# Decayed linear attention with rotary embedding, then routed mixture-of-experts feed-forward

A Trainium2 kernel in raw Bass, and a series of changes to it. Each change is traced through the code, then its result is given.

Every engine runs a loop over two halves of the batch, and each half has three phases: normalisation, routing and decay terms; attention over 8 groups of heads and 2 rows; and a feed-forward part over 18 slices and 2 row blocks. SP loads the weights in pieces into the two slots of `stage`; the scalar engine writes each piece's high part, gpsimd subtracts to get the low part, and the tensor engine's `mm3` adds three products into PSUM. The sums gather in `acc`, which is loaded from `x` at the start of a half and stored to `out` at its end. Counting semaphores, some given a starting count by SP, order the engines inside a phase. `end_phase` drains the four compute engines and joins them on `phase`.

## The inputs

The reference program's inputs, by name, type and shape:

~~~text
L0_attn_hidden_states: float32 [4, 512, 512]
L0_attn_Wq: float32 [4096, 512]
L0_attn_Wk: float32 [1024, 512]
L0_attn_Wv: float32 [1024, 512]
L0_attn_Wo: float32 [512, 4096]
L0_attn_Wg: float32 [4096, 512]
L0_attn_Win: float32 [32, 512]
L0_attn_dt_bias: float32 [32]
L0_attn_A_log_bias: float32 [32]
L0_attn_gnorm_w: float32 [128]
L0_ffn_router_w: float32 [512, 16]
L0_ffn_router_b: float32 [16]
L0_ffn_router_bias: float32 [16]
L0_ffn_ew1: float32 [16, 512, 128]
L0_ffn_eb1: float32 [16, 128]
L0_ffn_ew2: float32 [16, 512, 128]
L0_ffn_eb2: float32 [16, 128]
L0_ffn_ew3: float32 [16, 128, 512]
L0_ffn_eb3: float32 [16, 512]
L0_ffn_sw1: float32 [512, 256]
L0_ffn_sb1: float32 [256]
L0_ffn_sw2: float32 [512, 256]
L0_ffn_sb2: float32 [256]
L0_ffn_sw3: float32 [256, 512]
L0_ffn_sb3: float32 [512]
~~~

## The kernel

This version passes the check below. Parts that the changes do not touch are left out, as marked.

~~~python
from contextlib import ExitStack
import numpy as np
import concourse.bass as bass
from concourse import mybir
F32 = mybir.dt.float32
F32R = mybir.dt.float32r
ALU = mybir.AluOpType
ACT = mybir.ActivationFunctionType
AX = mybir.AxisListType
P = 128
HID = 512
KC = HID // P
H, KV, D = 32, 8, 128
HG = H // KV
B, L = 4, 512
NCH = L // P
HALVES = 2
ROWS = B // HALVES
NT = ROWS * NCH
TOK = NT * P
E, GROUPS = 16, 4
EG = E // GROUPS
SLICES = E + 2
RMS_EPS = 1e-5
LN_EPS = 1e-5
MASKED = -1e30
LW = H + E
STEPS = KV * ROWS
ATT_PIECES = 6 + 14 * KV
FFN_PIECES = 4 * (SLICES + 1)
HALF_PIECES = ATT_PIECES + FFN_PIECES
PW = 3 * 512 // 4
BLOCKS = ROWS * SLICES
CONSTS = 16
CONST_DMAS = 9
def build(nc, x, wq, wg, wkv, wo, wlog, dtb, alog, gnw, rb, rbias, w123, b1, b2, b3, cos, sin, gdram, out):
    ctx = ExitStack()
    with ctx:
        def sb(name, shape, dt=F32):
            return ctx.enter_context(nc.sbuf_tensor(name, shape, dt))
        def pb(name):
            return ctx.enter_context(nc.psum_tensor(name, [P, 512], F32))
# ... lines 43 to 118 left out
        def small(i):
            o = NT * LW + i * NH8
            return gflat[:, o:o + NH8].rearrange("p (t n) -> p t n", t=NT)
# ... lines 122 to 127 left out
        def route(o, n):
            return rflat[:, KC * LW + o:KC * LW + o + NT * n].rearrange("p (t n) -> p t n", t=NT)
# ... lines 130 to 134 left out
        PJ = [pb("PJ0"), pb("PJ1")]
        SC, TR, YI, YE, CS, OU = [pb(n) for n in ("SC", "TR", "YI", "YE", "CS", "OU")]
        STEP_N = {}
        def step_sem(name, n):
            s_ = ctx.enter_context(nc.semaphore(name))
            STEP_N[name] = (s_, n)
            return s_
        def sem(name):
            return ctx.enter_context(nc.semaphore(name))
        per_step = dict(
            proj=10, tr=2, score=4, cstate=3, yinter=3, yintra=4, ssq=4, oproj=4,
            vraw=1, ropehi=5, vhi=1, knhi=1, dec=4, expg=3, vwhi=3, whi=4, sthi=3, tanh=4, ysq=4, ssqc=4,
            rsln=1, rms=1, zhi=4,
            coef=1, roperd=5, rope=5, knlo=1, wsc=4, wlo=4, vwlo=3, stt=3, stlo=3, yt=3, y=4, gated=4, u=4, z=4, accd=4,
            ropelo=5, vlo=1, gmask=4, zlo=4,
        )
        LAGGED = {"oproj", "rsln", "rms", "zhi", "z", "accd", "zlo"}
        S = {k: sem("s_" + k) for k in per_step}
        const_in = sem("const_in")
        const_made = sem("const_made")
        passed = sem("passed")
        phase = sem("phase")
        x_in = [sem("x_in0"), sem("x_in1")]
        out_done = sem("out_done")
        wl_in = sem("wl_in")
        stg = [sem("stg0"), sem("stg1")]
        wscaled = sem("wscaled")
        wsplit_hi = sem("wsplit_hi")
        wsplit_lo = sem("wsplit_lo")
        gb_in = [sem("gb_in0"), sem("gb_in1")]
        g_out = sem("g_out")
        dseq = sem("dve_chain")
        aseq = sem("act_chain")
        ln_stats = sem("ln_stats")
        ln_std = sem("ln_std")
        xt_made = sem("xt_made")
# ... lines 171 to 198 left out
        def value(name, s, half, k):
            n = per_step[name]
            if name in LAGGED:
                s = s + half
            return n * (s + 1) + k
        class At:
            def __init__(self, eng, s, half):
                self.eng, self.s, self.half = eng, s, half
            def wait(self, name, k):
                self.put(S[name], value(name, self.s, self.half, k))
            def before(self, name, k):
                self.put(S[name], value(name, self.s, self.half, k - per_step[name]))
            def put(self, semaphore, count):
                if self.eng is nc.sync:
                    hold(self.eng, semaphore, count)
                else:
                    self.eng.wait_ge(semaphore, count)
        def piece_base(half):
            return half * HALF_PIECES
        NPH = 3
        def hold(eng, semaphore, count):
            eng.wait_ge(semaphore, count)
            eng.sem_inc(passed, 1)
        def end_phase(eng, half, k):
            eng.drain().then_inc(phase, 1)
            hold(eng, phase, half * (4 * NPH) + 4 * (k + 1))
        def wkvflat(t, j):
            return t[:, 2 * j:2 * j + 2, :].rearrange("p a b -> p (a b)")
        HH, HL = [vwh, sth], [vwl, stl]
        FW = [(wqfh, wqfl), (wgfh, wgfl)]
        def z_lo(pool, at, c):
            at.wait("zhi", c + 1)
            nc.gpsimd.tensor_tensor(zl[:], yb[:, c, :], zh[:].bitcast(F32), ALU.subtract).then_inc(S["zlo"], 1)
        block = ctx.enter_context(nc.Block())
        @block.sync
        def _(sp):
            for name, n in per_step.items():
                sp.sem_inc(S[name], n)
            sp.sem_inc(wsplit_lo, 2)
            sp.sem_inc(f_mul, 2)
            sp.sem_inc(f_lo, 1)
            sp.sem_inc(f_acc, 4)
            for dst, src in ((cosb[:], cos), (sinb[:], sin), (dtbb[:], dtb.partition_broadcast(P)),
                             (nA[:], alog.partition_broadcast(P)), (rbb[:], rb.partition_broadcast(P)),
                             (rbiasb[:], rbias.partition_broadcast(P)), (gn[:], gnw), (b1t[:], b1), (b2t[:], b2)):
                sp.dma_start(dst, src).then_inc(const_in, 16)
            def piece(half, n, src):
                hold(sp, wsplit_lo, piece_base(half) + n[0] + 1)
                sp.dma_start(stage[:, n[1], 0:src.shape[-1]], src).then_inc(stg[n[1]], 16)
            with sp.Fori(0, HALVES) as half:
                hold(sp, out_done, half * 32)
                xv = x[bass.ds(half, 1), :, :, :].rearrange("o t p n -> p (o t) n")
                for j in range(2):
                    sp.dma_start(acc[:, 4 * j:4 * j + 4, :], xv[:, 4 * j:4 * j + 4, :]).then_inc(x_in[j], 16)
                hold(sp, phase, half * (4 * NPH))
                sp.wait_ge(const_made, CONSTS)
                sp.dma_start(wlraw, wlog).then_inc(wl_in, 16)
                sp.dma_start(b3t, b3).then_inc(b3_in, 16)
                for j in range(2):
                    piece(half, (j, j % 2), wkv[0, j])
                for j in range(4):
                    piece(half, (2 + j, j % 2), wq[0, j])
                for a in range(2):
                    hold(sp, gt_copied, half * 2 + a + 1)
                    for t in range(4):
                        sp.dma_start(gdram[bass.ds(half, 1), :, 4 * a + t, :].rearrange("o h i -> (o h) i"),
                                     gT[t * H:(t + 1) * H, a, :]).then_inc(g_out, 16)
                hold(sp, g_out, (half + 1) * (16 * 8))
                hold(sp, phase, half * (4 * NPH) + 4)
                with sp.Fori(0, KV) as kv:
                    kvn = (kv + 1) % KV
                    for b in range(ROWS):
                        s = half * STEPS + kv * ROWS + b
                        at = At(sp, s, half)
                        def gload(c):
                            if c < 2:
                                at.before("expg", c + 2)
                                at.before("gmask", c + 3)
                            elif c == 2:
                                at.wait("gmask", 1)
                            else:
                                at.wait("expg", 1)
                                at.wait("gmask", 2)
                            src = gdram[bass.ds(half, 1), bass.ds(kv * HG, HG), b * NCH + c, :]
                            src = src.rearrange("o h i -> (o h) i").partition_broadcast(P)
                            sp.dma_start(gbc[:, c % 2, :].rearrange("p (h i) -> p h i", h=HG), src).then_inc(
                                gb_in[c % 2], 16)
                        def att_piece(j, src):
                            piece(half, (6 + kv * 14 + j, j % 2), src)
                        def row(w, k, j):
                            return w[bass.ds(k, 1), j].rearrange("o p n -> (o p) n")
# ... lines 290 to 306 left out
                            att_piece(8, row(wkv, kvn, 0))
                            att_piece(9, row(wkv, kvn, 1))
                            att_piece(10, row(wq, kvn, 0))
                            att_piece(11, row(wq, kvn, 1))
                            gload(3)
                            att_piece(12, row(wq, kvn, 2))
                            att_piece(13, row(wq, kvn, 3))
                def ffn_pieces(e, n0):
                    for i in range(4):
                        piece(half, (ATT_PIECES + n0 + i, i % 2),
                              w123[bass.ds(e, 1), :, i * PW:(i + 1) * PW].rearrange("o p n -> (o p) n"))
                ffn_pieces(0, 0)
                with sp.Fori(0, SLICES // 2) as ep:
                    for j in range(2):
                        ffn_pieces((ep * 2 + j + 1) % SLICES, ep * 8 + 4 * j + 4)
                hold(sp, phase, half * (4 * NPH) + 12)
                ov = out[bass.ds(half, 1), :, :, :].rearrange("o t p n -> p (o t) n")
                for j in range(2):
                    sp.dma_start(ov[:, 4 * j:4 * j + 4, :], acc[:, 4 * j:4 * j + 4, :]).then_inc(out_done, 16)
            sp.wait_ge(out_done, HALVES * 32)
        @block.gpsimd
        def _(pool):
            g = nc.gpsimd
            made = [0]
            def link(ins):
                made[0] += 1
                ins.then_inc(const_made, 1)
                pool.wait_ge(const_made, made[0])
            for t, v in ((ones, 1.0), (ident, 0.0), (upper, 1.0), (amask, 0.0), (before, 1.0), (lneps, LN_EPS),
                         (rmseps, RMS_EPS), (one, 1.0), (gate18, 1.0), (rs, 1.0)):
                link(g.memset(t[:], v))
            for t in (woh, wol):
                link(g.memset(t[:].bitcast(F32), 0.0))
            link(g.affine_select(out=ident[:], in_=ident[:], compare_op=ALU.not_equal, fill=1.0, base=0,
                                 pattern=[[-1, P]], channel_multiplier=1))
# ... lines 342 to 347 left out
            def split_lo(half, n, hi_out, lo_out):
                pool.wait_ge(wsplit_hi, piece_base(half) + n[0] + 1)
                g.tensor_tensor(lo_out, stage[:, n[1], 0:lo_out.shape[-1]], hi_out.bitcast(F32), ALU.subtract).then_inc(wsplit_lo, 1)
            with pool.Fori(0, HALVES) as half:
# ... lines 352 to 360 left out
                        def w_lo(j, hi_out, lo_out):
                            split_lo(half, (6 + kv * 14 + j, j % 2), hi_out, lo_out)
                        def gmasked(c):
                            pool.wait_ge(gb_in[c % 2], (s * 2 + c // 2 + 1) * 16)
                            if c < 2:
                                at.before("wlo", c + 3)
                            else:
                                at.wait("wlo", c - 1)
                            g.tensor_tensor(gm[:, c % 2, :].rearrange("p (h i) -> p h i", h=HG),
                                            gbc[:, c % 2, :].rearrange("p (h i) -> p h i", h=HG),
                                            amask[:].unsqueeze(1).broadcast_to([P, HG, P]),
                                            ALU.add).then_inc(S["gmask"], 1)
                        def rope_lo(i, hi, lo):
                            at.wait("ropehi", i + 1)
                            g.tensor_tensor(lo, t2[:, (5 * b + i) % 2, :], hi.bitcast(F32),
                                            ALU.subtract).then_inc(S["ropelo"], 1)
# ... lines 377 to 402 left out
                def ffn_lo(j, n0):
                    for i in range(4):
                        o = slice(i * PW, (i + 1) * PW)
                        split_lo(half, (ATT_PIECES + n0 + i, i % 2), FW[j][0][:, o], FW[j][1][:, o])
                ffn_lo(0, 0)
                with pool.Fori(0, SLICES // 2) as ep:
                    for j in range(2):
                        for blk in range(2):
                            f = half * BLOCKS + ep * 4 + 2 * j + blk
                            pool.wait_ge(f_hi, f + 1)
                            g.tensor_tensor(HL[blk][:], gm[:, blk, :], HH[blk][:].bitcast(F32),
                                            ALU.subtract).then_inc(f_lo, 1)
                            if blk == 0:
                                ffn_lo(1 - j, ep * 8 + 4 * j + 4)
                end_phase(pool, half, 2)
        @block.scalar
        def _(act):
            a = nc.scalar
            def split_hi(half, n, hi_out, scale=None):
                act.wait_ge(stg[n[1]], ((piece_base(half) + n[0] - n[1]) // 2 + 1) * 16)
                if scale is not None:
                    src = stage[:, n[1], 0:hi_out.shape[-1]]
                    a.activation(src, src, ACT.Copy, scale=scale[0]).then_inc(wscaled, 1)
                    act.wait_ge(wscaled, scale[1])
                a.activation(hi_out, stage[:, n[1], 0:hi_out.shape[-1]], ACT.Copy).then_inc(wsplit_hi, 1)
            act.wait_ge(const_in, 16 * CONST_DMAS)
            act.wait_ge(const_made, CONSTS)
            a.activation(gn[:], gn[:], ACT.Copy, scale=0.5).then_inc(aseq, 1)
            a.activation(b1t[:], b1t[:], ACT.Copy, scale=0.5).then_inc(aseq, 1)
            a.activation(nA[:], nA[:], ACT.Exp).then_inc(aseq, 1)
            act.wait_ge(aseq, 3)
            with act.Fori(0, HALVES) as half:
                act.wait_ge(wl_in, (half + 1) * 16)
                a.activation(wlh, wlraw, ACT.Copy).then_inc(wl_hi, 1)
                act.wait_ge(ln_stats, half + 1)
                a.activation(rstd[:], mv[:, :, 1], ACT.Sqrt, bias=lneps[:, 0:1]).then_inc(ln_std, 1)
                for t in range(NT):
                    act.wait_ge(xt_tr, half * NT + t + 1)
                    a.activation(xnh[:, :, t * P:(t + 1) * P], PJ[t % 2][:].rearrange("p (k n) -> p k n", k=KC),
                                 ACT.Copy).then_inc(xt_hi, 1)
                for j in range(2):
                    split_hi(half, (j, j % 2), wkvflat(wkvh, j))
                for j in range(4):
                    split_hi(half, (2 + j, j % 2), wqh[:, j, :])
                act.wait_ge(to_act, half * 4 + 1)
                a.activation(sm, sm, ACT.Exp).then_inc(to_dve, 1)
                act.wait_ge(to_act, half * 4 + 2)
                a.activation(ee, ee, ACT.Exp, scale=-1.0).then_inc(to_dve, 1)
                act.wait_ge(to_act, half * 4 + 3)
                a.activation(ll, uu, ACT.Ln).then_inc(to_dve, 1)
                act.wait_ge(to_act, half * 4 + 4)
                a.activation(wdec, wdec, ACT.Exp).then_inc(to_dve, 1)
                a.activation(cdec, cdec, ACT.Exp).then_inc(to_dve, 1)
                end_phase(act, half, 0)
                def rms_batch(at, half):
                    at.before("ssqc", 4)
                    a.activation(rs[:], rs[:], ACT.Ln, scale=1.0 / D, bias=rmseps[:, 0:1]).then_inc(S["rsln"], 1)
                    at.wait("rsln", 1)
                    a.activation(rs[:], rs[:], ACT.Exp, scale=-0.5).then_inc(S["rms"], 1)
                def z_hi(at, c):
                    at.wait("z", c + 1)
                    if c == 0:
                        at.before("oproj", 4)
                    else:
                        at.wait("oproj", c)
                    a.activation(zh[:], yb[:, c, :], ACT.Copy).then_inc(S["zhi"], 1)
                with act.Fori(0, KV) as kv:
                    for b in range(ROWS):
                        s = half * STEPS + kv * ROWS + b
                        at = At(act, s, half)
                        def w_hi(j, hi_out, scale=None):
                            split_hi(half, (6 + kv * 14 + j, j % 2), hi_out, scale)
                        def head(kind, c, h):
                            return hcoef[:, b, kind, c, h:h + 1]
                        def rope_hi(i, hi):
                            at.wait("rope", i + 1)
                            a.activation(hi, t2[:, (5 * b + i) % 2, :], ACT.Copy).then_inc(S["ropehi"], 1)
                        def decay(c):
                            at.wait("gmask", c + 1)
                            for h in range(HG):
                                gv = gm[:, c % 2, h * P:(h + 1) * P]
                                ins = a.activation(gv, gv, ACT.Exp, bias=head(0, c, h))
                            ins.then_inc(S["dec"], 1)
                        def exp_g(c):
                            at.wait("zlo", c + 1)
                            a.activation(yb[:, c, :], gbc[:, c % 2, :], ACT.Exp).then_inc(S["expg"], 1)
                        def vw_hi(c):
                            if c:
                                at.wait("cstate", c)
                            for h in range(HG):
                                ins = a.activation(vwh[:, h * P:(h + 1) * P], vf[:, c * P:(c + 1) * P], ACT.Copy,
                                                   scale=head(2, c, h))
                            ins.then_inc(S["vwhi"], 1)
# ... lines 496 to 546 left out
                        a.activation(rs[:, 3, :], TR[:], ACT.Copy).then_inc(S["ssqc"], 1)
                at = At(act, half * STEPS + STEPS, half)
                rms_batch(at, half)
                for c in range(NCH):
                    z_hi(at, c)
                end_phase(act, half, 1)
                def ffn_hi(j, n0):
                    for i in range(4):
                        split_hi(half, (ATT_PIECES + n0 + i, i % 2), FW[j][0][:, i * PW:(i + 1) * PW])
                ffn_hi(0, 0)
                with act.Fori(0, SLICES // 2) as ep:
                    for j in range(2):
                        for blk in range(2):
                            f = half * BLOCKS + ep * 4 + 2 * j + blk
                            bias = fb1[:, j:j + 1]
                            up = [PJ[0], TR][blk]
                            act.wait_ge(f_up, f + 1)
                            act.wait_ge(f_bias, half * (SLICES // 2) + ep + 1)
                            act.wait_ge(f_lo, f)
                            a.activation(t2[:, blk, :], up[:], ACT.Identity, scale=0.5, bias=bias)
                            a.activation(gm[:, blk, :], up[:], ACT.Tanh, scale=0.5, bias=bias).then_inc(f_act, 1)
                            act.wait_ge(f_mul, f + 3)
                            act.wait_ge(f_down, (f + half) * 4)
                            a.activation(HH[blk][:], gm[:, blk, :], ACT.Copy).then_inc(f_hi, 1)
                            if blk == 0:
                                act.wait_ge(f_down, (f + half) * 4 + 4)
                                ffn_hi(1 - j, ep * 8 + 4 * j + 4)
                end_phase(act, half, 2)
        @block.tensor
        def _(pe):
            def mm3(out_, a_hi, a_lo, b_hi, b_lo, first, last):
                nc.tensor.matmul(out_, a_hi, b_hi, start=first, stop=False)
                nc.tensor.matmul(out_, a_hi, b_lo, start=False, stop=False)
                return nc.tensor.matmul(out_, a_lo, b_hi, start=False, stop=last)
            pe.wait_ge(const_made, CONSTS)
            pe.wait_ge(const_in, 16 * CONST_DMAS)
            with pe.Fori(0, HALVES) as half:
                for t in range(NT):
                    pe.wait_ge(xt_made, half * NT + t + 1)
                    if t >= 2:
                        pe.wait_ge(xt_lo, half * NT + t - 1)
                    for k in range(KC):
                        ins = nc.tensor.transpose(PJ[t % 2][:, k * P:(k + 1) * P], t2[:, t % 2, k * P:(k + 1) * P],
                                                  ident[:])
                    ins.then_inc(xt_tr, 1)
                pe.wait_ge(wl_lo, half + 1)
                for t in range(NT):
                    pe.wait_ge(xt_lo, half * NT + t + 1)
                    ts = slice(t * P, (t + 1) * P)
                    for k in range(KC):
                        ins = mm3(CS[:, t * LW:(t + 1) * LW], xnh[:, k, ts], xnl[:, k, ts], wlh[:, k, :], wll[:, k, :],
                                  k == 0, k == KC - 1)
                ins.then_inc(logits, 1)
                pe.wait_ge(g_made, half + 1)
                nc.tensor.matmul(SC[:, 0:NH8], upper[:], gg.rearrange("p t n -> p (t n)"), start=True, stop=True)
                nc.tensor.matmul(YI[:, 0:NH8], ones[:], gg.rearrange("p t n -> p (t n)"), start=True,
                                 stop=True).then_inc(cums, 1)
                pe.wait_ge(gcum_made, half + 1)
                for i in range(2):
                    ins = nc.tensor.transpose(YE[:, i * P:(i + 1) * P], gcum[:, i * P:(i + 1) * P], ident[:])
                ins.then_inc(gtr, 1)
                pe.wait_ge(gate_made, half + 1)
                pe.wait_ge(b3_in, (half + 1) * 16)
                for t in range(NT):
                    if t:
                        pe.wait_ge(gateT_made, half * NT + t)
                    nc.tensor.transpose(OU[0:E + 1, 0:P], gate18[:, t, 1:E + 2], ident[:]).then_inc(gate_tr, 1)
                    pe.wait_ge(gateT_made, half * NT + t + 1)
                    if t:
                        pe.wait_ge(b3_added, half * NT + t)
                    nc.tensor.matmul(PJ[0][:], gateT, b3t, start=True, stop=True).then_inc(b3_done, 1)
                end_phase(pe, half, 0)
                def out_proj(at, c, row):
                    at.wait("zlo", c + 1)
                    if c == 0:
                        at.before("accd", 4)
                    else:
                        at.wait("accd", c)
                    for h in range(HG):
                        hs = slice(h * P, (h + 1) * P)
                        ins = mm3(OU[:], zh[:, hs], zl[:, hs], woh[:, h, :], wol[:, h, :], h == 0, h == HG - 1)
                    ins.then_inc(S["oproj"], 1)
                with pe.Fori(0, KV) as kv:
                    for b in range(ROWS):
                        s = half * STEPS + kv * ROWS + b
                        at = At(pe, s, half)
                        rows = slice(b * L, (b + 1) * L)
                        def weights(n):
                            pe.wait_ge(wsplit_lo, piece_base(half) + kv * 14 + 6 + n + 2)
                        def project(bank, wh_, wl_):
                            for k in range(KC):
                                ins = mm3(PJ[bank][:], wh_[k], wl_[k], xnh[:, k, rows], xnl[:, k, rows], k == 0,
                                          k == KC - 1)
                            ins.then_inc(S["proj"], 1)
                        def proj_q(j):
                            hs = slice(j * P, (j + 1) * P)
                            project(j % 2, [wqh[:, k, hs] for k in range(KC)], [wql[:, k, hs] for k in range(KC)])
                        def proj_g(j):
                            hs = slice(j * P, (j + 1) * P)
                            project(j % 2, [wgh[:, k, hs] for k in range(KC)], [wgl[:, k, hs] for k in range(KC)])
                        def scores(c):
                            if c == 0:
                                at.before("wsc", 4)
                            else:
                                at.wait("wsc", c)
                            cs = slice(c * P, (c + 1) * P)
                            mm3(SC[:].rearrange("p (h i) -> p h i", h=HG), kh[:, cs], kl[:, cs], qh[:, :, cs],
                                ql[:, :, cs], True, True).then_inc(S["score"], 1)
                        def chunk_state(c):
                            at.wait("vwlo", c + 1)
                            if c == 0:
                                at.before("stt", 3)
                            else:
                                at.wait("stt", c)
                            mm3(CS[:], knh[:, c, :], knl[:, c, :], vwh[:], vwl[:], True, True).then_inc(S["cstate"], 1)
                        def inter(c):
                            at.wait("stlo", c)
                            if c == 1:
                                at.before("yt", 3)
                            else:
                                at.wait("yt", c - 1)
                            cs = slice(c * P, (c + 1) * P)
                            for h in range(HG):
                                hs = slice(h * P, (h + 1) * P)
                                ins = mm3(YE[:, hs], sth[:, hs], stl[:, hs], qh[:, h, cs], ql[:, h, cs], True, True)
                            ins.then_inc(S["yinter"], 1)
                        def intra(c):
                            at.wait("wlo", c + 1)
                            if c == 0:
                                at.wait("vlo", 1)
                                at.before("y", 4)
                            else:
                                at.wait("y", c)
                            cs = slice(c * P, (c + 1) * P)
                            mm3(YI[:], vh[:, cs], vl[:, cs], wfh[:], wfl[:], True, True).then_inc(S["yintra"], 1)
                        def squares(c):
                            at.wait("ysq", c + 1)
                            if c:
                                at.wait("ssqc", c)
                            nc.tensor.matmul(TR[:], ones[:], y2[:], start=True, stop=True).then_inc(S["ssq"], 1)
# ... lines 687 to 692 left out
                        if b == 0:
                            weights(0)
                        at.wait("roperd", 1)
                        proj_q(0)
                        at.wait("vraw", 1)
                        at.before("ssqc", 4)
                        for i in range(4):
                            ins = nc.tensor.transpose(TR[:, i * P:(i + 1) * P], y2[:, i * P:(i + 1) * P], ident[:])
                        ins.then_inc(S["tr"], 1)
                        proj_q(1)
                        at.wait("rope", 1)
                        at.wait("vhi", 1)
                        for i in range(3):
                            ins = nc.tensor.transpose(TR[:, i * P:(i + 1) * P], t2[:, (5 * b) % 2, i * P:(i + 1) * P],
                                                      ident[:])
                        ins.then_inc(S["tr"], 1)
                        for j in (2, 3):
                            at.wait("roperd", j)
                            proj_q(j)
                        at.wait("knlo", 1)
                        at.wait("knhi", 1)
                        at.wait("ropelo", 5)
                        scores(0)
                        for c in range(NCH):
                            if b == 0:
                                weights(4)
                            if c < 2:
                                at.wait("roperd", 4 + c)
                            else:
                                at.wait("gated", c - 1)
                            proj_g(c)
                            if c < 3:
                                chunk_state(c)
                            if c:
                                inter(c)
                            if c < 3:
                                scores(c + 1)
                            intra(c)
                            if c:
                                squares(c - 1)
                            if b == 1:
                                weights(8)
                            out_proj(at, c, 1 - b)
                        squares(3)
                at = At(pe, half * STEPS + STEPS, half)
                for c in range(NCH):
                    out_proj(at, c, 1)
                end_phase(pe, half, 1)
                def down(f, blk, j):
                    pe.wait_ge(f_lo, f + 1)
                    for t, bank in enumerate((SC, YI, YE, OU)):
                        ts = slice(t * P, (t + 1) * P)
                        pe.wait_ge(f_acc, (f + half) * 4 + t + 1)
                        mm3(bank[:], HH[blk][:, ts], HL[blk][:, ts], FW[j][0][:, 1024:1536], FW[j][1][:, 1024:1536],
                            True, True).then_inc(f_down, 1)
                with pe.Fori(0, SLICES // 2) as ep:
                    for j in range(2):
                        pe.wait_ge(wsplit_lo, piece_base(half) + ATT_PIECES + ep * 8 + 4 * j + 4 + 2)
                        for blk in range(2):
                            f = half * BLOCKS + ep * 4 + 2 * j + blk
                            pe.wait_ge(f_mul, f + 1)
                            rows = slice(blk * L, (blk + 1) * L)
                            for i, bank in enumerate(([PJ[0], PJ[1]], [TR, CS])[blk]):
                                for k in range(KC):
                                    ws = slice(i * 512 + k * P, i * 512 + (k + 1) * P)
# ... lines 758 to 764 left out
        def _(dve):
            v = nc.vector
            PRO = 64
            dve.wait_ge(const_made, CONSTS)
            dve.wait_ge(const_in, 16 * CONST_DMAS)
            with dve.Fori(0, HALVES) as half:
                n = [0]
                def link(ins):
                    n[0] += 1
                    ins.then_inc(dseq, 1)
                    dve.wait_ge(dseq, half * PRO + n[0])
                for t in range(NT):
                    if t % 4 == 0:
                        dve.wait_ge(x_in[t // 4], (half + 1) * 16)
                    ins = v.bn_stats(bst[:, t, :], acc[:, t, :])
                link(ins)
# ... lines 781 to 783 left out
                ins.then_inc(ln_stats, 1)
                dve.wait_ge(ln_std, half + 1)
                link(v.reciprocal(rstd[:], rstd[:]))
                def normalise(t):
                    if t >= 2:
                        dve.wait_ge(xt_tr, half * NT + t - 1)
                    v.tensor_scalar(t2[:, t % 2, :], acc[:, t, :], mv[:, t, 0:1], rstd[:, t:t + 1], ALU.subtract,
                                    ALU.mult).then_inc(xt_made, 1)
                normalise(0)
                for t in range(NT):
                    if t + 1 < NT:
                        normalise(t + 1)
                    dve.wait_ge(xt_hi, half * NT + t + 1)
                    ts = slice(t * P, (t + 1) * P)
                    v.tensor_tensor(xnl[:, :, ts], PJ[t % 2][:].rearrange("p (k n) -> p k n", k=KC),
                                    xnh[:, :, ts].bitcast(F32), ALU.subtract).then_inc(xt_lo, 1)
                    if t == 0:
                        dve.wait_ge(wl_hi, half + 1)
                        v.tensor_tensor(wll, wlraw, wlh.bitcast(F32), ALU.subtract).then_inc(wl_lo, 1)
                def bc(ap, shape, axis):
                    return ap.unsqueeze(axis).broadcast_to(shape)
                dve.wait_ge(logits, half + 1)
                link(v.tensor_copy(gflat[:, 0:NT * LW], CS[:, 0:NT * LW]))
                lgr = lg[:, :, H:LW]
# ... lines 808 to 812 left out
                v.tensor_tensor(ee, zz, dd, ALU.max).then_inc(to_act, 1)
                dve.wait_ge(to_dve, half * 5 + 2)
                link(v.tensor_scalar(uu, ee, 1.0, None, ALU.add))
                v.tensor_scalar(dd, uu, 1.0, None, ALU.subtract).then_inc(to_act, 1)
                dve.wait_ge(to_dve, half * 5 + 3)
                link(v.tensor_scalar(gg, dd, 0.0, None, ALU.is_equal))
                link(v.tensor_tensor(ll, ll, gg, ALU.add))
# ... lines 820 to 825 left out
                v.tensor_scalar(gg, gg, -1.0, None, ALU.mult).then_inc(g_made, 1)
                dve.wait_ge(cums, half + 1)
                link(v.tensor_copy(gcum, SC[:, 0:NH8]))
                gc3 = gcum.rearrange("p (t n) -> p t n", t=NT)
# ... lines 830 to 833 left out
                for i in range(2):
                    if i == 0:
                        dve.wait_ge(gtr, half + 1)
                    v.tensor_copy(gT[:, i, :], YE[:, i * P:(i + 1) * P]).then_inc(gt_copied, 1)
                link(v.tensor_reduce(sum1[:, :, 0], sm, AX.X, ALU.add))
# ... lines 839 to 861 left out
                v.scalar_tensor_tensor(gate18[:, :, 1:E + 1], rk, 2.0, sc_, ALU.is_lt, ALU.mult).then_inc(gate_made, 1)
                dve.wait_ge(to_dve, half * 5 + 5)
                v.tensor_tensor(wdec, wdec, dt, ALU.mult)
                for t in range(NT):
                    dve.wait_ge(gate_tr, half * NT + t + 1)
                    if t:
                        dve.wait_ge(b3_done, half * NT + t)
                    v.tensor_copy(gateT, OU[0:E + 1, 0:P]).then_inc(gateT_made, 1)
                    dve.wait_ge(b3_done, half * NT + t + 1)
                    v.tensor_tensor(acc[:, t, :], acc[:, t, :], PJ[0][:], ALU.add).then_inc(b3_added, 1)
                v.memset(yb[:], 0.0)
# ... lines 873 to 876 left out
                def late_z(at, c):
                    at.wait("rms", 1)
                    at.before("u", c + 1)
                    v.tensor_tensor(yb[:, c, :], yb[:, c, :], rs[:, c, :], ALU.mult).then_inc(S["z"], 1)
                def late_acc(at, c, row):
                    at.wait("oproj", c + 1)
                    tile = acc[:, row * NCH + c, :]
                    v.tensor_tensor(tile, tile, OU[:], ALU.add).then_inc(S["accd"], 1)
                with dve.Fori(0, KV) as kv:
                    for b in range(ROWS):
                        s = half * STEPS + kv * ROWS + b
                        at = At(dve, s, half)
                        def head(kind, c, h):
                            return hcoef[:, b, kind, c, h:h + 1]
                        def rope(i, bank):
# ... lines 892 to 906 left out
                            v.tensor_tensor(t2[hd:D, slot, :], PJ[bank][0:hd, :], sinb[hd:D, :],
                                            ALU.mult).then_inc(S["roperd"], 1)
                            at.wait("roperd", i + 1)
                            v.tensor_tensor(t2[:, slot, :], t1[:], t2[:, slot, :], ALU.add).then_inc(S["rope"], 1)
                        def weigh(c):
                            at.wait("score", c + 1)
                            at.wait("dec", c + 1)
                            for h in range(HG):
                                hs = slice(h * P, (h + 1) * P)
                                ins = v.scalar_tensor_tensor(gm[:, c % 2, hs], SC[:, hs], head(1, c, h),
                                                             gm[:, c % 2, hs], ALU.mult, ALU.mult)
                            ins.then_inc(S["wsc"], 1)
                        def vw_lo(c):
                            at.wait("vwhi", c + 1)
                            for h in range(HG):
                                hs = slice(h * P, (h + 1) * P)
                                ins = v.scalar_tensor_tensor(vwl[:, hs], vf[:, c * P:(c + 1) * P], head(2, c, h),
                                                             vwh[:, hs].bitcast(F32), ALU.mult, ALU.subtract)
                            ins.then_inc(S["vwlo"], 1)
# ... lines 926 to 939 left out
                        for c in range(NCH):
# ... lines 941 to 944 left out
                            v.scalar_tensor_tensor(gate[:, c, :], gate[:, c, :], 1.0, PJ[c % 2][:], ALU.add,
                                                   ALU.mult).then_inc(S["gated"], 1)
                            if c < 3:
                                at.wait("cstate", c + 1)
# ... lines 949 to 978 left out
                            late_acc(at, c, 1 - b)
                        for c in range(NCH):
                            at.wait("ysq", c + 1)
                            if c == 0:
                                at.wait("gated", 4)
                            yv = yb[:, c, :].rearrange("p (h i) -> p h i", h=HG)
                            v.tensor_tensor(yv, yv, gate[:, :, c * P:(c + 1) * P], ALU.mult).then_inc(S["u"], 1)
                at = At(dve, half * STEPS + STEPS, half)
                for c in range(NCH):
                    late_z(at, c)
                for c in range(NCH):
                    late_acc(at, c, 1)
                end_phase(dve, half, 1)
                def add_down(f, blk, col):
                    for t, bank in enumerate((SC, YI, YE, OU)):
                        dve.wait_ge(f_down, (f + half) * 4 + t + 1)
                        tile = acc[:, blk * NCH + t, :]
                        v.scalar_tensor_tensor(tile, bank[:], gate18[:, blk * NCH + t, bass.ds(col, 1)], tile,
                                               ALU.mult, ALU.add).then_inc(f_acc, 1)
                with dve.Fori(0, SLICES // 2) as ep:
                    v.tensor_copy(fb1[:], b1t[:, bass.ds(ep * 2, 2)]).then_inc(f_bias, 1)
                    for j in range(2):
                        for blk in range(2):
                            f = half * BLOCKS + ep * 4 + 2 * j + blk
                            e = ep * 2 + j
                            gv = gm[:, blk, :]
                            dve.wait_ge(f_act, f + 1)
                            v.scalar_tensor_tensor(gv, gv, 1.0, t2[:, blk, :], ALU.add, ALU.mult).then_inc(f_silu, 1)
                            dve.wait_ge(f_silu, f + 1)
                            v.scalar_tensor_tensor(gv, [PJ[1], CS][blk][:], b2t[:, bass.ds(e, 1)], gv, ALU.add,
                                                   ALU.mult).then_inc(f_mul, 1)
                            add_down(f, 1 - blk, e + 1 if blk else e)
                add_down((half + 1) * BLOCKS, 1, SLICES)
                end_phase(dve, half, 2)
_OUT = (HALVES, NT, P, HID)
def kernel(**inputs):
# ... lines 1015 to 1019 left out
    def by_group(w, n):
        return w.reshape(KV, n, KC, P).transpose(0, 2, 3, 1)
# ... lines 1022 to 1024 left out
    def up(we, ws):
        w = np.concatenate([we, ws.reshape(HID, 2, P).transpose(1, 0, 2)])
        return w.reshape(SLICES, KC, P, P).transpose(0, 2, 1, 3).reshape(SLICES, P, HID)
# ... lines 1028 to 1046 left out
    for name, w in arrays.items():
        w = np.ascontiguousarray(w)
        feed[f"in_{name}"] = w
        args[name] = nc.dram_tensor(f"in_{name}", w.shape, mybir.dt.from_np(w.dtype), kind="ExternalInput").ap()
    args["gdram"] = nc.dram_tensor("decay_exponents", (HALVES, H, NT, P), F32, kind="Internal").ap()
    args["out"] = nc.dram_tensor("out", _OUT, F32, kind="ExternalOutput").ap()
# ... lines 1053 to 1056 left out
~~~

## The check

Each version is built for the chip and then run in the instruction-level simulator with its race detector on. The run must end, and the outputs must be finite and agree with the reference within bounds. A version can fail by a data race (a PSUM bank conflict among them), a semaphore race, a deadlock, NaN or inf, wrong values, a read of memory that it has not written, or a refusal by the build. The simulator fills memory that was never written with NaN and refuses most reads of bytes that still belong to an earlier tile.

## Change 1, to the kernel above

~~~diff
--- before.py
+++ after.py
@@ -221,7 +221,7 @@
             eng.sem_inc(passed, 1)
         def end_phase(eng, half, k):
             eng.drain().then_inc(phase, 1)
-            hold(eng, phase, half * (4 * NPH) + 4 * (k + 1))
+            hold(eng, phase, half * (4 * NPH) + 4 * (k + 2))
         def wkvflat(t, j):
             return t[:, 2 * j:2 * j + 2, :].rearrange("p a b -> p (a b)")
         HH, HL = [vwh, sth], [vwl, stl]
@@ -236,7 +236,10 @@
                 sp.sem_inc(S[name], n)
             sp.sem_inc(wsplit_lo, 2)
             sp.sem_inc(f_mul, 2)
-            sp.sem_inc(f_lo, 1)
+            sp.sem_inc(f_lo, 2)
+            sp.sem_inc(f_down, 4)
+            sp.sem_inc(phase, 4)
+            sp.sem_inc(out_done, 32)
             sp.sem_inc(f_acc, 4)
             for dst, src in ((cosb[:], cos), (sinb[:], sin), (dtbb[:], dtb.partition_broadcast(P)),
                              (nA[:], alog.partition_broadcast(P)), (rbb[:], rb.partition_broadcast(P)),
@@ -246,11 +249,11 @@
                 hold(sp, wsplit_lo, piece_base(half) + n[0] + 1)
                 sp.dma_start(stage[:, n[1], 0:src.shape[-1]], src).then_inc(stg[n[1]], 16)
             with sp.Fori(0, HALVES) as half:
-                hold(sp, out_done, half * 32)
+                hold(sp, out_done, (half + 1) * 32)
                 xv = x[bass.ds(half, 1), :, :, :].rearrange("o t p n -> p (o t) n")
                 for j in range(2):
                     sp.dma_start(acc[:, 4 * j:4 * j + 4, :], xv[:, 4 * j:4 * j + 4, :]).then_inc(x_in[j], 16)
-                hold(sp, phase, half * (4 * NPH))
+                hold(sp, phase, half * (4 * NPH) + 4)
                 sp.wait_ge(const_made, CONSTS)
                 sp.dma_start(wlraw, wlog).then_inc(wl_in, 16)
                 sp.dma_start(b3t, b3).then_inc(b3_in, 16)
@@ -264,7 +267,7 @@
                         sp.dma_start(gdram[bass.ds(half, 1), :, 4 * a + t, :].rearrange("o h i -> (o h) i"),
                                      gT[t * H:(t + 1) * H, a, :]).then_inc(g_out, 16)
                 hold(sp, g_out, (half + 1) * (16 * 8))
-                hold(sp, phase, half * (4 * NPH) + 4)
+                hold(sp, phase, half * (4 * NPH) + 8)
                 with sp.Fori(0, KV) as kv:
                     kvn = (kv + 1) % KV
                     for b in range(ROWS):
@@ -319,11 +322,11 @@
                 with sp.Fori(0, SLICES // 2) as ep:
                     for j in range(2):
                         ffn_pieces((ep * 2 + j + 1) % SLICES, ep * 8 + 4 * j + 4)
-                hold(sp, phase, half * (4 * NPH) + 12)
+                hold(sp, phase, half * (4 * NPH) + 16)
                 ov = out[bass.ds(half, 1), :, :, :].rearrange("o t p n -> p (o t) n")
                 for j in range(2):
                     sp.dma_start(ov[:, 4 * j:4 * j + 4, :], acc[:, 4 * j:4 * j + 4, :]).then_inc(out_done, 16)
-            sp.wait_ge(out_done, HALVES * 32)
+            sp.wait_ge(out_done, (HALVES + 1) * 32)
         @block.gpsimd
         def _(pool):
             g = nc.gpsimd
@@ -562,14 +565,14 @@
                             up = [PJ[0], TR][blk]
                             act.wait_ge(f_up, f + 1)
                             act.wait_ge(f_bias, half * (SLICES // 2) + ep + 1)
-                            act.wait_ge(f_lo, f)
+                            act.wait_ge(f_lo, f + 1)
                             a.activation(t2[:, blk, :], up[:], ACT.Identity, scale=0.5, bias=bias)
                             a.activation(gm[:, blk, :], up[:], ACT.Tanh, scale=0.5, bias=bias).then_inc(f_act, 1)
                             act.wait_ge(f_mul, f + 3)
-                            act.wait_ge(f_down, (f + half) * 4)
+                            act.wait_ge(f_down, (f + half) * 4 + 4)
                             a.activation(HH[blk][:], gm[:, blk, :], ACT.Copy).then_inc(f_hi, 1)
                             if blk == 0:
-                                act.wait_ge(f_down, (f + half) * 4 + 4)
+                                act.wait_ge(f_down, (f + half) * 4 + 8)
                                 ffn_hi(1 - j, ep * 8 + 4 * j + 4)
                 end_phase(act, half, 2)
         @block.tensor
~~~

This change gives `f_lo`, `f_down`, `phase` and `out_done` larger starting counts and raises the waits on them in `end_phase`, the sync block and the scalar block. Two things are to be checked: whether the `f_lo` wait in `down` lets PE read `HL[blk]` only after gpsimd has written it, and whether the `f_down` wait in `add_down` lets DVE read each bank only after its matmuls.

gpsimd's subtraction adds 1 to `f_lo` per block, on top of a start that is now 2. DVE pairs block f with `add_down(f, 1 - blk, ...)`, so call f deals with block f − 1. `pe.wait_ge(f_lo, f + 1)` is unchanged: at f = 1 it asks for 2, which the start alone supplies, so PE may read `HL[0]` before block 0's subtraction writes it. This is a fault, and it needs f = 1.

Each `mm3` in `down` adds 1 to `f_down` when its bank is written, and `f_down` now starts at 4. In block 0 of half 0, `add_down(0, 1, 0)` asks for 1, 2, 3 and 4, all covered by the start. DVE arrives there through `f_act` and `f_silu`, which count none of `down`'s writes. PE passes its `f_acc` wait of 1 against a start of 4 and writes `SC` while DVE's `scalar_tensor_tensor` reads `SC`. The Trainium skill (PSUM — Partial Sum Buffer) states that two engines on one bank and quadrant collide. This comes one block before the `HL` fault.

Verdict: it fails with a data race.

Result: the version failed with a data race.

~~~text
PsumBankConflict: PSUM bank conflict (core 0): DVE READ(SC) and the earlier PE WRITE(SC) both use PSUM bank 2, partitions 0-31, and nothing orders them: the earlier instruction is PE instruction #4191 and engine DVE is only synchronized with PE instructions through #4188. Two engines may not access one 2048-byte PSUM bank within the same 32-partition quadrant at the same time, reads included and whether or not their bytes overlap (here partitions 0-127 on PE and 0-127 on DVE): the bank is one single-ported RAM per partition and the hardware does not arbitrate. On trn2 the NEFF runs to completion and NRT reports TRAINIUM_NC_ERROR_TYPE_PSUM_COLLISION (NRT_EXEC_COMPLETED_WITH_ERR, code 1004), a colliding read can return corrupted data and a colliding Activation or DVE write is mostly dropped; measured for every pairing of a PE write, an Activation read or write and a DVE read or write in one block, clean across quadrants and across banks. Order the two with a semaphore wait, or put them on different banks. (neuron-cc's scheduler fences such pairs, in a pass concourse does not run; Tile serializes the accesses to each PSUM bank.)
[cut]
~~~

## Change 2, to the kernel above

~~~diff
--- before.py
+++ after.py
@@ -221,7 +221,7 @@
             eng.sem_inc(passed, 1)
         def end_phase(eng, half, k):
             eng.drain().then_inc(phase, 1)
-            hold(eng, phase, half * (4 * NPH) + 4 * (k + 1))
+            hold(eng, phase, half * (4 * NPH) + 4 * (k + 2))
         def wkvflat(t, j):
             return t[:, 2 * j:2 * j + 2, :].rearrange("p a b -> p (a b)")
         HH, HL = [vwh, sth], [vwl, stl]
@@ -236,7 +236,10 @@
                 sp.sem_inc(S[name], n)
             sp.sem_inc(wsplit_lo, 2)
             sp.sem_inc(f_mul, 2)
-            sp.sem_inc(f_lo, 1)
+            sp.sem_inc(f_lo, 2)
+            sp.sem_inc(f_down, 4)
+            sp.sem_inc(phase, 4)
+            sp.sem_inc(out_done, 32)
             sp.sem_inc(f_acc, 4)
             for dst, src in ((cosb[:], cos), (sinb[:], sin), (dtbb[:], dtb.partition_broadcast(P)),
                              (nA[:], alog.partition_broadcast(P)), (rbb[:], rb.partition_broadcast(P)),
@@ -246,11 +249,11 @@
                 hold(sp, wsplit_lo, piece_base(half) + n[0] + 1)
                 sp.dma_start(stage[:, n[1], 0:src.shape[-1]], src).then_inc(stg[n[1]], 16)
             with sp.Fori(0, HALVES) as half:
-                hold(sp, out_done, half * 32)
+                hold(sp, out_done, (half + 1) * 32)
                 xv = x[bass.ds(half, 1), :, :, :].rearrange("o t p n -> p (o t) n")
                 for j in range(2):
                     sp.dma_start(acc[:, 4 * j:4 * j + 4, :], xv[:, 4 * j:4 * j + 4, :]).then_inc(x_in[j], 16)
-                hold(sp, phase, half * (4 * NPH))
+                hold(sp, phase, half * (4 * NPH) + 4)
                 sp.wait_ge(const_made, CONSTS)
                 sp.dma_start(wlraw, wlog).then_inc(wl_in, 16)
                 sp.dma_start(b3t, b3).then_inc(b3_in, 16)
@@ -264,7 +267,7 @@
                         sp.dma_start(gdram[bass.ds(half, 1), :, 4 * a + t, :].rearrange("o h i -> (o h) i"),
                                      gT[t * H:(t + 1) * H, a, :]).then_inc(g_out, 16)
                 hold(sp, g_out, (half + 1) * (16 * 8))
-                hold(sp, phase, half * (4 * NPH) + 4)
+                hold(sp, phase, half * (4 * NPH) + 8)
                 with sp.Fori(0, KV) as kv:
                     kvn = (kv + 1) % KV
                     for b in range(ROWS):
@@ -319,11 +322,11 @@
                 with sp.Fori(0, SLICES // 2) as ep:
                     for j in range(2):
                         ffn_pieces((ep * 2 + j + 1) % SLICES, ep * 8 + 4 * j + 4)
-                hold(sp, phase, half * (4 * NPH) + 12)
+                hold(sp, phase, half * (4 * NPH) + 16)
                 ov = out[bass.ds(half, 1), :, :, :].rearrange("o t p n -> p (o t) n")
                 for j in range(2):
                     sp.dma_start(ov[:, 4 * j:4 * j + 4, :], acc[:, 4 * j:4 * j + 4, :]).then_inc(out_done, 16)
-            sp.wait_ge(out_done, HALVES * 32)
+            sp.wait_ge(out_done, (HALVES + 1) * 32)
         @block.gpsimd
         def _(pool):
             g = nc.gpsimd
@@ -562,14 +565,14 @@
                             up = [PJ[0], TR][blk]
                             act.wait_ge(f_up, f + 1)
                             act.wait_ge(f_bias, half * (SLICES // 2) + ep + 1)
-                            act.wait_ge(f_lo, f)
+                            act.wait_ge(f_lo, f + 1)
                             a.activation(t2[:, blk, :], up[:], ACT.Identity, scale=0.5, bias=bias)
                             a.activation(gm[:, blk, :], up[:], ACT.Tanh, scale=0.5, bias=bias).then_inc(f_act, 1)
                             act.wait_ge(f_mul, f + 3)
-                            act.wait_ge(f_down, (f + half) * 4)
+                            act.wait_ge(f_down, (f + half) * 4 + 4)
                             a.activation(HH[blk][:], gm[:, blk, :], ACT.Copy).then_inc(f_hi, 1)
                             if blk == 0:
-                                act.wait_ge(f_down, (f + half) * 4 + 4)
+                                act.wait_ge(f_down, (f + half) * 4 + 8)
                                 ffn_hi(1 - j, ep * 8 + 4 * j + 4)
                 end_phase(act, half, 2)
         @block.tensor
@@ -739,7 +742,7 @@
                     out_proj(at, c, 1)
                 end_phase(pe, half, 1)
                 def down(f, blk, j):
-                    pe.wait_ge(f_lo, f + 1)
+                    pe.wait_ge(f_lo, f + 2)
                     for t, bank in enumerate((SC, YI, YE, OU)):
                         ts = slice(t * P, (t + 1) * P)
                         pe.wait_ge(f_acc, (f + half) * 4 + t + 1)
@@ -991,7 +994,7 @@
                 end_phase(dve, half, 1)
                 def add_down(f, blk, col):
                     for t, bank in enumerate((SC, YI, YE, OU)):
-                        dve.wait_ge(f_down, (f + half) * 4 + t + 1)
+                        dve.wait_ge(f_down, (f + half) * 4 + t + 5)
                         tile = acc[:, blk * NCH + t, :]
                         v.scalar_tensor_tensor(tile, bank[:], gate18[:, blk * NCH + t, bass.ds(col, 1)], tile,
                                                ALU.mult, ALU.add).then_inc(f_acc, 1)
~~~

This change gives `f_lo`, `f_down`, `phase` and `out_done` larger starting counts and raises waits on them in `end_phase` and the sync, scalar, tensor and vector code. Two things are to be checked: whether every wait on these semaphores rises by exactly what its starting count rose, and whether `out_done`, at 32 before its first DMA, still counts both stores of each half.

The starts rise by 1 for `f_lo`, 4 for `f_down`, 4 for `phase` and 32 for `out_done`. The `f_lo` waits go from `f` to `f + 1` on the scalar engine and from `f + 1` to `f + 2` in `down`. Both scalar `f_down` waits rise by 4, and `add_down` goes from `t + 1` to `t + 5`. For `phase`, `end_phase` and SP's three holds each rise by 4. Each wait therefore still needs the same number of real increments: `add_down(0, ...)` asks for 5 on `SC`, the start plus one `mm3`. SP issues the starting increments before its first hold, so nothing can withhold them.

Two stores of 16 per half take `out_done` from 32 to 64 and then 96. The hold asks for 32 in half 0 and 64 in half 1; the last wait asks for 96. The Trainium skill (DMA: Bandwidth & Descriptors) says a DMA's semaphore must be 0 at first DMA use, but it describes completion as increments adding up to 16, so the start of 32 only shifts the total. 64 and 96 are each reached only when every store issued so far has landed.

Verdict: it passes the check.

Result: the version passed the check.

## Change 3, on top of change 2

~~~diff
--- before.py
+++ after.py
@@ -267,7 +267,7 @@
                         sp.dma_start(gdram[bass.ds(half, 1), :, 4 * a + t, :].rearrange("o h i -> (o h) i"),
                                      gT[t * H:(t + 1) * H, a, :]).then_inc(g_out, 16)
                 hold(sp, g_out, (half + 1) * (16 * 8))
-                hold(sp, phase, half * (4 * NPH) + 8)
+                hold(sp, phase, half * (4 * NPH) + 4)
                 with sp.Fori(0, KV) as kv:
                     kvn = (kv + 1) % KV
                     for b in range(ROWS):
@@ -322,7 +322,7 @@
                 with sp.Fori(0, SLICES // 2) as ep:
                     for j in range(2):
                         ffn_pieces((ep * 2 + j + 1) % SLICES, ep * 8 + 4 * j + 4)
-                hold(sp, phase, half * (4 * NPH) + 16)
+                hold(sp, phase, half * (4 * NPH) + 12)
                 ov = out[bass.ds(half, 1), :, :, :].rearrange("o t p n -> p (o t) n")
                 for j in range(2):
                     sp.dma_start(ov[:, 4 * j:4 * j + 4, :], acc[:, 4 * j:4 * j + 4, :]).then_inc(out_done, 16)
~~~

This change lowers by 4 the two `phase` counts that sync holds on before the `KV` loop and before the output stores. Two things are to be checked: whether `gload` writes `gbc` only after every earlier use of those bytes in the half is finished, and whether the `out` DMAs read `acc` only after the half's last `add_down` has written it.

`phase` starts at 4, so the hold before the `KV` loop now asks only for the start plus earlier halves' drains; in half 0 it passes at once. `gload` still stands behind `hold(sp, g_out, (half + 1) * (16 * 8))`, and its own `expg` and `gmask` holds cover the printed readers of `gbc`, `exp_g` and `gmasked`. Those readers do not lean on the lowered hold, so this place does not decide.

The stores stand behind 12 in half 0: the start of 4 plus the 8 drains of two phases. The feed-forward drains are not in it. In the feed-forward part SP's only other brake is `piece`. Its last piece, 75, holds for the split of piece 73, which follows `ffn_hi` at f = 34, behind `f_down` at 34 * 4 + 8 = 144. That is `down` for f = 34, whose `f_acc` waits cover the adds through `add_down(33, ...)`. Nothing covers `add_down(34, 1, 17)`, which writes `acc[:, 4, :]` first. SP's store with j = 1 reads `acc[:, 4:8, :]` unordered against that write, and `add_down(36, 1, SLICES)` is still to come.

Verdict: it fails with a data race.

Result: the version failed with a data race.

~~~text
RaceCondition: Single-core race (core 0)
READ(acc) without proper synchronization with prior op WRITE(acc) which is DVE instruction #1750, but this READ is only synchronized with DVE instructions through #1749. The current op is SDMA packets on HWDGE queue of SP (qSPDynamicHW) engines 0,1,2,3,4,5,6,7,8,9,10,11,12,13,14,15 (#280 on engine 0).
Prior Instruction I-4535 : DVE TensorScalarPtr out=[dt.float32@acc_set+2048:[[4096, 128], [1, 512]]] in=[dt.float32@SC_set:[[512, 128], [1, 512]], dt.float32@gate18_set:R[DVE_tmp_4540][[152, 128], [1, 1]], dt.float32@acc_set+2048:[[4096, 128], [1, 512]]] op0=AluOpType.mult reverse0=False op1=AluOpType.add reverse1=False apply_transpose=False is_tensor_scalar_addr=False is_scalar_tensor_tensor=True is_tensor_tensor_scan=False negate_second_output=False  update:S[f_acc]++1
[cut]
~~~

## Change 4, on top of change 2

~~~diff
--- before.py
+++ after.py
@@ -326,7 +326,7 @@
                 ov = out[bass.ds(half, 1), :, :, :].rearrange("o t p n -> p (o t) n")
                 for j in range(2):
                     sp.dma_start(ov[:, 4 * j:4 * j + 4, :], acc[:, 4 * j:4 * j + 4, :]).then_inc(out_done, 16)
-            sp.wait_ge(out_done, (HALVES + 1) * 32)
+            sp.wait_ge(out_done, HALVES * 32)
         @block.gpsimd
         def _(pool):
             g = nc.gpsimd
~~~

This change lowers the sync engine's final wait on `out_done` from `(HALVES + 1) * 32` to `HALVES * 32`. Two things are to be checked: whether the loop's `out_done` hold keeps the second half's `x` load from overwriting `acc` before the first half's stores have read it, and whether both stores of the last half are known to have landed in `out` when the kernel ends.

SP starts `out_done` at 32 and each store adds 16, so the two stores of a half take it to 64 and then to 96. The loop's `hold(sp, out_done, (half + 1) * 32)` asks for 32 in half 0, which is the start, and for 64 in half 1, which needs the full 16 of both earlier stores. The second half's `x` loads are issued behind that hold, and a full count means the data has landed, so `acc` has been read before it is overwritten.

The last wait now asks for `HALVES * 32` = 64. SP already met 64 at the top of half 1. It then issues that half's two stores, and `sp.dma_start` does not wait for its transfer. `sp.wait_ge(out_done, HALVES * 32)` is thus satisfied before either store posts an increment, and it is the sync block's last line. The other engines close with `end_phase`, which counts drains of compute engines on `phase`. The increments from 64 to 96 are awaited by no engine, so the program can end with the second half of `out` still in flight.

Verdict: it fails with a semaphore race.

Result: the version failed with a semaphore race.

~~~text
SemaphoreRace: The program ends on core 0 but no engine of the core is ordered after these semaphore increments. Wait for each on core 0 before the program ends (a plain Pool drain also waits for Pool's own DMAs):
  semaphore $148 out_done: SP (I-664) (incremented it to 80), SP (I-665) (incremented it to 96)
~~~

## Change 5, on top of change 2

~~~diff
--- before.py
+++ after.py
@@ -565,7 +565,7 @@
                             up = [PJ[0], TR][blk]
                             act.wait_ge(f_up, f + 1)
                             act.wait_ge(f_bias, half * (SLICES // 2) + ep + 1)
-                            act.wait_ge(f_lo, f + 1)
+                            act.wait_ge(f_lo, f)
                             a.activation(t2[:, blk, :], up[:], ACT.Identity, scale=0.5, bias=bias)
                             a.activation(gm[:, blk, :], up[:], ACT.Tanh, scale=0.5, bias=bias).then_inc(f_act, 1)
                             act.wait_ge(f_mul, f + 3)
~~~

This change lowers the scalar engine's `f_lo` wait before the `Identity` and `Tanh` activations from `f + 1` to `f`. Two things are to be checked: whether `Tanh` overwrites `gm[:, blk, :]` only after gpsimd's subtraction for block `f - 2` has read it, and whether the first blocks of each half write `gm` only after the preceding phase's reads of it.

`f_lo` starts at 2, so `act.wait_ge(f_lo, f)` covers only blocks through f − 3, while `gm[:, blk, :]` was last read by gpsimd for block f − 2. For odd f, the scalar engine's block f − 1 has blk 0 and waits for `f_down` at (f − 1 + half) * 4 + 8. That includes `down` for f − 1, which waited for `f_lo` at f + 1: f − 1 subtractions, through block f − 2.

For even f past a half's first block, with slice e, `act.wait_ge(f_up, f + 1)` follows PE's `wsplit_lo` wait, which needs slice e's four pieces split. gpsimd runs that `ffn_lo` after block f − 2's subtraction. The Trainium skill (GPSIMD Engine Reference) says an instruction completes when all eight cores are done, and a core starts the next one as it finishes its share, so that subtraction is finished.

The first two blocks of a half follow `end_phase(act, half, 1)`. It asks half * 12 + 12: the start of 4, earlier halves' drains, and all eight drains of this half's first two phases. The attention's reads of `gm` are over by then.

Verdict: it passes the check.

Result: the version passed the check.
